# A change to a kernel

A Trainium2 kernel in raw Bass. Each change is traced through the code before it is run; then its result is given, and at the end why.

## The inputs

From the reference program:

~~~python
kernel_name = 'mk_adaln_d1_jaxref_r8_3aa023'
~~~

The reference program's inputs, by name, type and shape:

~~~text
L0_attn_x: float32 [4, 1024, 256]
L0_attn_Wk: float32 [256, 256]
L0_attn_bk: float32 [256]
L0_attn_Wv: float32 [256, 256]
L0_attn_bv: float32 [256]
L0_attn_Wr: float32 [256, 256]
L0_attn_br: float32 [256]
L0_attn_Wo: float32 [256, 256]
L0_attn_bo: float32 [256]
L0_attn_tmk: float32 [1, 1, 256]
L0_attn_tmv: float32 [1, 1, 256]
L0_attn_tmr: float32 [1, 1, 256]
L0_attn_time_decay: float32 [256]
L0_attn_time_first: float32 [256]
L0_ffn_gate_w: float32 [8, 256]
L0_ffn_Wg: float32 [8, 256, 64]
L0_ffn_Wu: float32 [8, 256, 64]
L0_ffn_Wd: float32 [8, 64, 256]
L0_ffn_sWg: float32 [256, 128]
L0_ffn_sWu: float32 [256, 128]
L0_ffn_sWd: float32 [128, 256]
L0_c: float32 [4, 256]
L0_wmod: float32 [256, 1536]
~~~

## The kernel

This version passes the check below. Parts that the changes do not touch are left out, as marked.

~~~python
from collections import namedtuple
from contextlib import ExitStack
import concourse.bass as bass
from concourse import mybir
ALU = mybir.AluOpType
ACT = mybir.ActivationFunctionType
AX = mybir.AxisListType
F32 = mybir.dt.float32
F32R = mybir.dt.float32r
P = 128
B, T, H = 4, 1024, 256
KH = H // P
CH = 512
TT = CH // P
NC = B * T // CH
E, M = 8, 64
NP = E * M // P
NB = NP + 1
EPS = 1e-5
START = -1e30
K, V, R, O = range(4)
NROWS = 18
EXP_SET = "natural_log_exp_and_others"
SILU_SET = "silu_and_others"
Chunk = namedtuple("Chunk", "n batch half")
def chunk(n):
    return Chunk(n, n // 2, n % 2) if 0 <= n < NC else None
def of_chunk(emit):
    def emit_if(c, *args):
        if c:
            emit(c, *args)
    return emit_if
def adaln_rwkv_moe(nc, x, Wk, bk, Wv, bv, Wr, br, Wo, bo, tmk, tmv, tmr, time_decay, time_first,
                   gate_w, Wg, Wu, Wd, sWg, sWu, sWd, cond, wmod, out):
    x_chunks = x.rearrange("b (g t p) h -> (b g) p t h", t=TT, p=P)
    out_chunks = out.rearrange("b (g t p) h -> (b g) p t h", t=TT, p=P)
    with ExitStack() as ctx:
        def sb(name, shape, dt=F32):
            return ctx.enter_context(nc.sbuf_tensor(name, shape, dt))
        def sem(name):
            return ctx.enter_context(nc.semaphore(name))
        ident = sb("ident", [P, P])
        sel = sb("sel", [P, NP, P], F32R)
        prio = sb("prio", [P, TT, E])
        small = sb("small", [P, 3, TT])
        rows = sb("rows", [NROWS, P])
        cond_rows = sb("cond_rows", [2 * B, P])
        cols = sb("cols", [P, NROWS])
        condT = sb("condT", [P, 2 * B])
        decay = sb("decay", [P, KH])
        fall = sb("fall", [P, KH])
        minus_tf = sb("minus_tf", [P, KH])
# ... lines 53 to 58 left out
        WT = sb("WT", [P, 4, KH, H])
# ... lines 60 to 73 left out
        ev = sb("ev", [P, KH, CH])
        tmp = sb("tmp", [P, KH, CH])
        oT = sb("oT", [P, KH, CH])
        yT = sb("yT", [P, KH, CH])
        x1_third = sb("x1_third", [P, TT, H])
        h2_h = sb("h2_h", [P, KH, CH], F32R)
        h2_l = sb("h2_l", [P, KH, CH], F32R)
        rt = sb("rt", [P, 8, TT, E])
        r1 = sb("r1", [P, 7, TT])
        comb = sb("comb", [P, TT, 2 * E], F32R)
        combT = sb("combT", [P, CH], F32R)
        lgT = sb("lgT", [2 * E, CH])
        pool_x = sb("pool_x", [P, 3 * TT * H])
        pool_n = sb("pool_n", [P, 2 * KH * CH])
        pool_g = sb("pool_g", [P, NB * CH])
        act = sb("act", [P, NB, CH])
        wmod_sb = pool_x[:, :].rearrange("p (k q) -> p k q", k=KH)
        x1 = [pool_x[:, h * TT * H:(h + 1) * TT * H].rearrange("p (t h) -> p t h", t=TT) for h in range(2)]
        x1.append(x1_third[:, :, :])
        h2 = pool_x[:, 2 * TT * H:].rearrange("p (k n) -> p k n", k=KH)
        w_nat = act[:, 0:4, :].rearrange("p w (a h) -> p w a h", a=KH)
        num = pool_n[:, 0:KH * CH].rearrange("p (k n) -> p k n", k=KH)
        den = pool_n[:, KH * CH:].rearrange("p (k n) -> p k n", k=KH)
        w_up = pool_g[:, :].rearrange("p (k g n) -> p k g n", k=KH, g=2)
        sg = pool_g[:, :].rearrange("p (e n) -> p e n", e=NB)
        sel_f = tmp[0:2 * E, 0, :].rearrange("p (i n) -> p i n", i=NP)
        rec = arg[:, 0, :, :]
        rw = num
        mm = [ctx.enter_context(nc.psum_tensor(f"mm{i}", [P, CH], F32)) for i in range(4)]
        yo = [ctx.enter_context(nc.psum_tensor(f"yo{i}", [P, CH], F32)) for i in range(2)]
        tp = ctx.enter_context(nc.psum_tensor("tp", [P, CH], F32))
        cb = ctx.enter_context(nc.psum_tensor("cb", [P, CH], F32))
        comb_bank = {1: cb, 2: cb, 3: cb, 4: tp}
        UP_BANK = (0, 1, 2, 3, 0, 3, 0, 1, 2, 0)
        PROJECT_BANK = (1, 2, 3, 1, 2, 3)
        MODS = (0, 1, 3, 4, 2, 5)
        class Norm:
            def __init__(self, name):
                self.stats = sb(f"{name}_stats", [P, TT, 6])
                self.mv = sb(f"{name}_mv", [P, TT, 2])
                self.ve = sb(f"{name}_ve", [P, TT])
                self.rstd = sb(f"{name}_rstd", [P, TT])
# ... lines 116 to 128 left out
        consts_done, ident_done, sel_done = sem("consts_done"), sem("ident_done"), sem("sel_done")
        zeros_done = sem("zeros_done")
# ... lines 131 to 171 left out
        comb_done = sem("comb_done")
        comb_turned = sem("comb_turned")
        combT_done = sem("combT_done")
        comb_mm = sem("comb_mm")
# ... lines 176 to 178 left out
        act_done = sem("act_done")
# ... lines 180 to 187 left out
        ROUTE_STEPS = 18
        N_CONSTS2 = 4
        block = ctx.enter_context(nc.Block())
        def wait(eng, s, value):
            if value > 0:
                eng.wait_ge(s, value)
        @block.sync
        def _(sp):
            def load(c):
                wait(sp, x1_done, 2 * (c.n - 1))
                sp.dma_start(x_in[c.half][:, :, :], x_chunks[c.n]).then_inc(x_loaded[c.half], 16)
            def store(c):
                sp.wait_ge(x2_done, 2 * (c.n + 1))
                sp.dma_start(out_chunks[c.n], x1[c.n % 3][:, :, :]).then_inc(stored[c.n % 3], 16)
            load(chunk(0))
            for kc in range(KH):
                sp.dma_start(wmod_sb[:, kc, 0:2 * H], wmod[kc * P:(kc + 1) * P, 0:2 * H]).then_inc(mod_in, 16)
            for w, src in enumerate((Wk, Wv, Wr)):
                sp.dma_start(w_nat[:, w, :, :], src.rearrange("(a p) h -> p a h", p=P)).then_inc(sq_in[w], 16)
            for r0, src in ((6, bk), (8, bv), (10, br), (14, time_first)):
                sp.dma_start(rows[r0:r0 + KH, :], src).then_inc(rows_in, 16)
            sp.dma_start(rows[16:18, :], bo.rearrange("(a h) -> a h", h=P)).then_inc(rows_in, 16)
            for kc in range(KH):
                sp.dma_start(wmod_sb[:, kc, 2 * H:], wmod[kc * P:(kc + 1) * P, 2 * H:]).then_inc(mod2_in, 16)
            sp.dma_start(w_nat[:, O, :, :], Wo.rearrange("(a p) h -> p a h", p=P)).then_inc(sq_in[O], 16)
            load(chunk(1))
            sp.dma_start(gw[:, :], gate_w).then_inc(gw_in, 16)
            for kc in range(KH):
                for g, (routed, shared) in enumerate(((Wg, sWg), (Wu, sWu))):
                    sp.dma_start(w_up[:, kc, g, P:].rearrange("p (e m) -> p e m", m=M),
                                 routed[:, kc * P:(kc + 1) * P, :].rearrange("e p m -> p e m")).then_inc(up_in, 16)
                    sp.dma_start(w_up[:, kc, g, 0:P], shared[kc * P:(kc + 1) * P, :]).then_inc(up_in, 16)
            sp.dma_start(w_dn[:, 1:, :], Wd.rearrange("(i e) m h -> (e m) i h", e=2)).then_inc(dn_in, 16)
            sp.dma_start(w_dn[:, 0, :], sWd).then_inc(dn_in, 16)
            load(chunk(2))
            for n in range(NC - 1):
                if chunk(n + 3):
                    load(chunk(n + 3))
                store(chunk(n))
            last = chunk(NC - 1)
            for k in range(2):
                sp.wait_ge(x2_done, 2 * last.n + k + 1)
                sp.dma_start(out_chunks[last.n][:, 2 * k:2 * k + 2, :], x1[last.n % 3][:, 2 * k:2 * k + 2, :]
                             ).then_inc(stored[last.n % 3], 16)
            for h in range(3):
                sp.wait_ge(stored[h], 16 * len([n for n in range(NC) if n % 3 == h])
                           + (16 if last.n % 3 == h else 0))
        @block.gpsimd
        def _(pool):
            nc.gpsimd.memset(ident[:, :], 0.0).then_inc(consts_done, 1)
            nc.gpsimd.memset(sel_f[:, :, :], 0.0).then_inc(consts_done, 1)
            nc.gpsimd.memset(small[:, 0, :], EPS).then_inc(consts_done, 1)
            nc.gpsimd.memset(small[:, 1, :], -0.5).then_inc(consts_done, 1)
            nc.gpsimd.memset(small[:, 2, :], 0.0).then_inc(consts_done, 1)
            pool.wait_ge(consts_done, 5)
            nc.gpsimd.affine_select(out=ident[:, :], in_=ident[:, :], compare_op=ALU.not_equal, fill=1.0,
                                    base=0, pattern=[[-1, P]], channel_multiplier=1).then_inc(ident_done, 1)
            for part in range(2):
                wait(pool, sel_done, part)
                nc.gpsimd.affine_select(
                    out=sel_f[:, :, :].rearrange("p i (e m) -> p i e m", m=M),
                    in_=sel_f[:, :, :].rearrange("p i (e m) -> p i e m", m=M),
                    compare_op=ALU.not_equal, fill=1.0, base=-E * part,
                    pattern=[[-2, NP], [-1, 2], [0, M]], channel_multiplier=1).then_inc(sel_done, 1)
            def rstd(norm, c):
                wait(pool, norm.mv_done, TT * (c.n + 1))
                wait(pool, norm.xn_done, TT * c.n)
                nc.gpsimd.tensor_tensor(norm.ve[:, :], norm.mv[:, :, 1], small[:, 0, :], ALU.add
                                        ).then_inc(norm.pool_step, 1)
                pool.wait_ge(norm.pool_step, 3 * c.n + 1)
                nc.gpsimd.tensor_tensor(norm.rstd[:, :], norm.ve[:, :], small[:, 1, :], ALU.pow
                                        ).then_inc(norm.pool_step, 1)
                pool.wait_ge(norm.pool_step, 3 * c.n + 2)
                nc.gpsimd.tensor_tensor(norm.mr[:, :], norm.mv[:, :, 0], norm.rstd[:, :], ALU.mult
                                        ).then_inc(norm.pool_step, 1)
                pool.wait_ge(norm.pool_step, 3 * c.n + 3)
                nc.gpsimd.tensor_tensor(norm.shift[:, :], small[:, 2, :], norm.mr[:, :], ALU.subtract
                                        ).then_inc(norm.rstd_done, 1)
            rstd(norm1, chunk(0))
            rstd(norm1, chunk(1))
            for n in range(NC):
                rstd(norm2, chunk(n))
                if chunk(n + 2):
                    rstd(norm1, chunk(n + 2))
        @block.scalar
        def _(ac):
            def normalise(norm, src, c):
                ac.wait_ge(norm.rstd_done, c.n + 1)
                wait(ac, norm.turned, KH * c.n)
                for t in range(TT):
                    nc.scalar.activation(norm.xn[:, t, :], src[:, t, :], ACT.Identity,
                                         bias=norm.shift[:, t:t + 1], scale=norm.rstd[:, t:t + 1]
                                         ).then_inc(norm.xn_done, 1)
            @of_chunk
            def normalise1(c):
                normalise(norm1, x_in[c.half], c)
            @of_chunk
            def normalise2(c):
                normalise(norm2, x1[c.n % 3], c)
            def mod_of(n, kc, c):
                return modc[:, n, kc, c.batch:c.batch + 1]
            @of_chunk
            def affine1(c, kc):
                src = (tp, cb)[kc] if c.n < 2 else tp
                ac.wait_ge(norm1.turned, KH * c.n + kc + 1)
                wait(ac, mixed_done, 3 * KH * c.n)
                if c.n == 0:
                    ac.wait_ge(modc_done, 2)
# ... lines 296 to 303 left out
            def affine2(c, kc):
                src = (tp, cb)[kc]
                if c.n == 0:
                    ac.wait_ge(modc_done, 4)
                ac.wait_ge(norm2.turned, KH * c.n + kc + 1)
                scale, shift = mod_of(3, kc, c), mod_of(2, kc, c)
                nc.scalar.activation(h2_h[:, kc, :], src[:, :], ACT.Identity, bias=shift, scale=scale)
                nc.scalar.activation(h2[:, kc, :], src[:, :], ACT.Identity, bias=shift, scale=scale
                                     ).then_inc(norm2.h_done, 1)
            @of_chunk
            def add_bias(c, j):
                w, kc = divmod(j, KH)
                ac.wait_ge(kvr_mm, 3 * KH * c.n + j + 1)
                nc.scalar.activation(kv[:, w, kc, :], mm[PROJECT_BANK[j]][:, :], ACT.Identity,
                                     bias=bias_cols[w][:, kc:kc + 1]).then_inc(kv_done, 1)
            @of_chunk
            def part_mix(c, w):
                if w == 0:
                    wait(ac, kvr_mm, 3 * KH * c.n)
                for kc in range(KH):
                    if w == 0:
                        ac.wait_ge(norm1.h_done, KH * c.n + kc + 1)
                    nc.scalar.activation(mixed[:, w, kc, :], hT[c.half][:, kc, 0:CH], ACT.Identity,
                                         scale=rest[:, KH * w + kc:KH * w + kc + 1]).then_inc(part_mixed, 1)
            def fall_of(c, j, h, sign, bias):
                ac.wait_ge(gain_done, KH * c.n + h + 1)
                nc.scalar.activation(arg[:, j, h, :], tmp[:, h, :], ACT.Relu, scale=sign, bias=bias[:, h:h + 1]
                                     ).then_inc(relu_done, 1)
            @of_chunk
            def state_falls(c, h):
                fall_of(c, 1, h, -1.0, decay)
                fall_of(c, 0, h, 1.0, fall)
            @of_chunk
            def state_exponentials(c, h):
                for n, j in enumerate((1, 0)):
                    ac.wait_ge(relu_done, 4 * KH * c.n + 2 * h + n + 1)
                    nc.scalar.activation(arg[:, j, h, :], arg[:, j, h, :], ACT.Exp, scale=-1.0
                                         ).then_inc(exp_done, 1)
            @of_chunk
            def output_falls(c):
                for j, sign, bias in ((2, 1.0, col["tf"]), (3, -1.0, minus_tf)):
                    for h in range(KH):
                        fall_of(c, j, h, sign, bias)
            @of_chunk
            def output_exponential(c, j):
                ac.wait_ge(relu_done, 4 * KH * c.n + KH * (j + 1))
                nc.scalar.activation(arg[:, j, :, :], arg[:, j, :, :], ACT.Exp, scale=-1.0).then_inc(exp_done, 1)
            @of_chunk
            def reciprocal_seed(c):
                ac.wait_ge(den_done, c.n + 1)
                nc.scalar.activation(rec, den, ACT.Ln).then_inc(ln_done, 1)
                ac.wait_ge(ln_done, c.n + 1)
                nc.scalar.activation(rec, rec, ACT.Exp, scale=-1.0).then_inc(rec_done, 1)
            @of_chunk
            def tanh_r(c):
                for kc in range(KH):
                    ac.wait_ge(kvr_mm, 3 * KH * c.n + 2 * KH + kc + 1)
                    nc.scalar.activation(sgm[:, kc, :], mm[PROJECT_BANK[4 + kc]][:, :], ACT.Tanh, scale=0.5,
                                         bias=half_br[:, kc:kc + 1]).then_inc(sgm_done, 1)
            @of_chunk
            def silu(c, e):
                ac.wait_ge(up_mm, 2 * (NB * c.n + e) + 1)
                nc.scalar.activation(sg[:, e, :], mm[UP_BANK[2 * e]][:, :], ACT.Silu).then_inc(silu_done, 1)
            @of_chunk
            def attn_out(c, oc):
                ac.wait_ge(attn_mm, KH * c.n + oc + 1)
                if c.n == 0:
                    ac.wait_ge(gates_done, 1)
                nc.scalar.activation(oT[:, oc, :], yo[oc][:, :], ACT.Identity,
                                     scale=gates[:, 0, oc, c.batch:c.batch + 1],
                                     bias=gate_bo[:, oc, c.batch:c.batch + 1]).then_inc(oT_done, 1)
            @of_chunk
            def down_out(c, oc):
                ac.wait_ge(down_mm, KH * c.n + oc + 1)
                nc.scalar.activation(yT[:, oc, :], yo[oc][:, :], ACT.Identity,
                                     scale=gates[:, 1, oc, c.batch:c.batch + 1]).then_inc(yT_done, 1)
            @of_chunk
            def logits_out(c):
                ac.wait_ge(lgT_mm, c.n + 1)
                nc.scalar.activation(lgT[:, :], cb[0:2 * E, :], ACT.Identity).then_inc(lgT_done, 1)
            @of_chunk
            def gap_out(c):
                ac.wait_ge(gap_done, c.n + 1)
                nc.scalar.activation(r1[:, 3, :], r1[:, 2, :], ACT.Tanh, scale=0.5).then_inc(gap_tanh, 1)
            @of_chunk
            def comb_out(c):
                ac.wait_ge(comb_turned, c.n + 1)
                nc.scalar.activation(combT[0:2 * E, :], cb[0:2 * E, :], ACT.Identity).then_inc(combT_done, 1)
            def split_up(kc):
                ac.wait_ge(up_in, 8 * 16)
                for gu in range(2):
                    nc.scalar.activation(w_up_h[:, kc, gu, :], w_up[:, kc, gu, :], ACT.Identity
                                         ).then_inc(up_hi_done, 1)
            def first_step():
                cur, nxt = chunk(0), chunk(1)
                normalise1(nxt)
                reciprocal_seed(cur)
# ... lines 401 to 424 left out
            def step(n):
# ... lines 426 to 429 left out
                reciprocal_seed(cur)
                affine1(nxt, 0)
                nc.scalar.preload_act_table_set(SILU_SET)
                tanh_r(cur)
                affine1(nxt, 1)
                silu(prev, 0)
                logits_out(prev)
                part_mix(nxt, 0)
                down_out(before, 0)
                down_out(before, 1)
                silu(prev, 1)
                part_mix(nxt, 1)
                part_mix(nxt, 2)
                attn_out(cur, 0)
                attn_out(cur, 1)
                gap_out(prev)
                add_bias(nxt, 0)
                silu(prev, 2)
                add_bias(nxt, 1)
                comb_out(prev)
                state_falls(nxt, 0)
                silu(prev, 3)
                silu(prev, 4)
                nc.scalar.preload_act_table_set(EXP_SET)
                state_exponentials(nxt, 0)
                add_bias(nxt, 2)
                state_falls(nxt, 1)
                state_exponentials(nxt, 1)
# ... lines 458 to 488 left out
            for dst in (gw_hl[:, :, 0:E], gwT[:, :, :]):
                nc.scalar.activation(dst, cb[:, 0:KH * E].rearrange("p (k e) -> p k e", k=KH),
                                     ACT.Identity).then_inc(gwt_done, 1)
            first_step()
            for n in range(1, NC + 2):
                step(n)
        @block.tensor
        def _(pe):
            def turn(norm, c, kc, dst):
                for t in range(TT):
                    last = nc.tensor.transpose(dst[:, t * P:(t + 1) * P], norm.xn[:, t, kc * P:(kc + 1) * P],
                                               ident[:, :])
                last.then_inc(norm.turned, 1)
            @of_chunk
            def turn1(c, kc):
                if kc == 0:
                    pe.wait_ge(norm1.xn_done, TT * (c.n + 1))
                    if c.n >= 2:
                        pe.wait_ge(norm2.h_done, KH * (c.n - 2) + 1)
                elif c.n == 1:
                    pe.wait_ge(gwt_done, 2)
                else:
                    pe.wait_ge(norm1.h_done, KH * c.n + 1)
                turn(norm1, c, kc, cb if kc == 1 and c.n == 1 else tp)
            @of_chunk
            def turn2(c):
                pe.wait_ge(norm2.xn_done, TT * (c.n + 1))
                if c.n:
                    pe.wait_ge(act_done, NP * c.n)
                else:
                    pe.wait_ge(norm1.h_done, KH * 2)
                turn(norm2, c, 0, tp)
                turn(norm2, c, 1, cb)
            @of_chunk
            def project(c, parts):
                for j in parts:
                    w, oc = divmod(j, KH)
                    if oc == 0:
                        pe.wait_ge(mixed_done, 3 * KH * c.n + KH * (w + 1))
                        if c.n == 0:
                            pe.wait_ge(wt_done, w + 1)
                    if j == 5:
                        pe.wait_ge(kv_done, 4 * c.n + 3)
                    elif c.n >= 2:
                        pe.wait_ge(*((prod_done, NB * (c.n - 2) + 1), (silu_done, NB * (c.n - 2) + 2),
                                     (prod_done, NB * (c.n - 2) + 3), (prod_done, NB * (c.n - 2) + 4),
                                     (silu_done, NB * (c.n - 2) + 5))[j])
                    elif j >= 3:
                        pe.wait_ge(kv_done, 4 * c.n + j - 2)
                    elif c.n == 1:
                        pe.wait_ge(*((kv_done, 4), (sgm_done, 1), (sgm_done, 2))[j])
                    for kc in range(KH):
                        last = nc.tensor.matmul(mm[PROJECT_BANK[j]][:, :], WT[:, w, kc, oc * P:(oc + 1) * P],
                                                mixed[:, w, kc, :], start=(kc == 0), stop=(kc == KH - 1))
                    last.then_inc(kvr_mm, 1)
            @of_chunk
            def attn(c):
                pe.wait_ge(rw_done, c.n + 1)
                if c.n == 0:
                    pe.wait_ge(wt_done, 4)
                    pe.wait_ge(gwt_done, 2)
                    pe.wait_ge(gates_done, 1)
                elif c.n == 1:
                    pe.wait_ge(x1_done, 2)
                else:
                    pe.wait_ge(yT_done, KH * (c.n - 1))
                for oc in range(KH):
                    for kc in range(KH):
                        last = nc.tensor.matmul(yo[oc][:, :], WT[:, O, kc, oc * P:(oc + 1) * P], rw[:, kc, :],
                                                start=(kc == 0), stop=(kc == KH - 1))
                    last.then_inc(attn_mm, 1)
            def turn_out(src, dst_done):
                for t in range(TT):
                    for oc in range(KH):
                        at = (t % 2) * H + oc * P
                        last = nc.tensor.transpose(yo[t // 2][:, at:at + P], src[:, oc, t * P:(t + 1) * P],
                                                   ident[:, :])
                    if t % 2:
                        last.then_inc(dst_done, 1)
            @of_chunk
            def turn_attn(c):
                pe.wait_ge(oT_done, KH * (c.n + 1))
                if c.n >= 2:
                    pe.wait_ge(x2_done, 2 * (c.n - 1))
                turn_out(oT, attn_turned)
            @of_chunk
            def logits(c):
                pe.wait_ge(h2lo_done, c.n + 1)
                if c.n == 0:
                    pe.wait_ge(gwt_done, 3)
                for kc in range(KH):
                    nc.tensor.matmul(cb[0:2 * E, :], gw_hl[:, kc, :], h2_h[:, kc, :],
                                     start=(kc == 0), stop=False, skip_group_check=True)
                    last = nc.tensor.matmul(cb[0:E, :], gw_hl[:, kc, 0:E], h2_l[:, kc, :],
                                            start=False, stop=(kc == KH - 1), skip_group_check=True)
                last.then_inc(lgT_mm, 1)
            @of_chunk
            def turn_logits(c):
                pe.wait_ge(lgT_done, c.n + 1)
                if chunk(c.n + 2):
                    pe.wait_ge(norm1.h_done, KH * (c.n + 3))
                for t in range(TT):
                    last = nc.tensor.transpose(tp[:, 2 * E * t:2 * E * (t + 1)], lgT[:, t * P:(t + 1) * P],
                                               ident[0:2 * E, 0:2 * E])
                last.then_inc(logits_mm, 1)
            @of_chunk
            def turn_comb(c):
                pe.wait_ge(comb_done, c.n + 1)
                for t in range(TT):
                    last = nc.tensor.transpose(cb[0:2 * E, t * P:(t + 1) * P], comb[:, t, :].bitcast(F32),
                                               ident[:, :])
                last.then_inc(comb_turned, 1)
            @of_chunk
            def up(c, i):
                e, gu = divmod(i, 2)
                if i == 0:
                    pe.wait_ge(h2lo_done, c.n + 1)
                    if c.n == 0:
                        pe.wait_ge(up_lo_done, 4)
                mine = NB * c.n
                last_of = c.n == NC - 1
                ends = c.n >= NC - 2
                if i == 0:
                    wait(pe, prod_done, mine)
                elif i == 1:
                    pe.wait_ge(*((prod_done, mine - 1) if last_of else (kv_done, 4 * (c.n + 2))))
                elif i == 2:
                    pe.wait_ge(*((silu_done, mine) if last_of else (sgm_done, KH * (c.n + 1) + 1)))
                elif i == 3:
                    pe.wait_ge(*((prod_done, mine - 2) if last_of else (sgm_done, KH * (c.n + 2))))
                elif i == 4:
                    pe.wait_ge(silu_done, mine + 1)
                elif i == 5:
                    pe.wait_ge(prod_done, mine + 2)
                elif i == 6:
                    pe.wait_ge(silu_done, mine + 3)
                elif i == 7:
                    pe.wait_ge(*((prod_done, mine + 1) if ends else (kv_done, 4 * (c.n + 2) + 1)))
                elif i == 8:
                    pe.wait_ge(*((silu_done, mine + 2) if ends else (kv_done, 4 * (c.n + 2) + 2)))
                else:
                    pe.wait_ge(silu_done, mine + 4)
                n = 0
                for w, rhs in ((w_up_h, h2_h), (w_up_h, h2_l), (w_up_l, h2_h)):
                    for kc in range(KH):
                        last = nc.tensor.matmul(mm[UP_BANK[i]][:, :], w[:, kc, gu, e * P:(e + 1) * P],
                                                rhs[:, kc, :], start=(n == 0), stop=(n == 3 * KH - 1))
                        n += 1
                last.then_inc(up_mm, 1)
            @of_chunk
            def spread_comb(c, e):
                if e == 1:
                    pe.wait_ge(combT_done, c.n + 1)
                elif e < 4:
                    pe.wait_ge(act_done, NP * c.n + e - 1)
                nc.tensor.matmul(comb_bank[e][:, :], sel[:, e - 1, :], combT[:, :], start=True, stop=True
                                 ).then_inc(comb_mm, 1)
            @of_chunk
            def down(c, oc):
                if oc == 0:
                    pe.wait_ge(act_done, NP * (c.n + 1))
                    pe.wait_ge(prod_done, NB * (c.n + 1))
                    if c.n == 0:
                        pe.wait_ge(dn_in, 32)
                if c.n == NC - 1:
                    pe.wait_ge(x2_done, 2 * c.n - 1 + oc)
                else:
                    pe.wait_ge(x1_done, 2 * c.n + 3 + oc)
                for e in range(NB):
                    last = nc.tensor.matmul(yo[oc][:, :], w_dn[:, e, oc * P:(oc + 1) * P], act[:, e, :],
                                            start=(e == 0), stop=(e == NB - 1))
                last.then_inc(down_mm, 1)
            @of_chunk
            def turn_down(c):
                pe.wait_ge(yT_done, KH * (c.n + 1))
                if chunk(c.n + 2):
                    pe.wait_ge(oT_done, KH * (c.n + 3))
                turn_out(yT, down_turned)
            def step(n):
# ... lines 668 to 672 left out
                logits(prev)
                up(prev, 2)
                up(prev, 3)
                turn_logits(prev)
                up(prev, 4)
                if n == 0:
                    project(nxt, (0, 1))
                    attn(cur)
                else:
                    attn(cur)
                    project(nxt, (0, 1))
                turn_down(before)
                up(prev, 5)
                up(prev, 6)
                turn_comb(prev)
                up(prev, 7)
                spread_comb(prev, 1)
                up(prev, 8)
                turn_attn(cur)
                spread_comb(prev, 2)
                up(prev, 9)
                spread_comb(prev, 3)
                spread_comb(prev, 4)
                project(nxt, (2, 3, 4, 5))
                down(prev, 0)
                turn2(cur)
                down(prev, 1)
            def modulation(parts):
                for n, q in parts:
                    for oc in range(KH):
                        for kc in range(KH):
                            at = (n * KH + oc) * B
                            last = nc.tensor.matmul(
                                yo[0][:, at:at + B], wmod_sb[:, kc, q * H + oc * P:q * H + (oc + 1) * P],
                                condT[:, :].rearrange("p (b k) -> p k b", k=KH)[:, kc, :],
                                start=(kc == 0), stop=(kc == KH - 1))
                last.then_inc(modc_mm, 1)
            def turn_square(w, dst):
                pe.wait_ge(sq_in[w], 16)
                for kc in range(KH):
                    for oc in range(KH):
                        last = nc.tensor.transpose(dst[:, kc * H + oc * P:kc * H + (oc + 1) * P],
                                                   w_nat[:, w, oc, kc * P:(kc + 1) * P], ident[:, :])
                last.then_inc(w_turned, 1)
            pe.wait_ge(ident_done, 1)
            pe.wait_ge(cond_in, 16)
            nc.tensor.transpose(mm[0][:, 0:2 * B], cond_rows[:, :], ident[0:2 * B, 0:2 * B]).then_inc(cond_turned, 1)
            pe.wait_ge(cond_done, 1)
            pe.wait_ge(mod_in, 2 * 16)
            mods = list(enumerate(MODS))
            modulation(mods[:2])
            pe.wait_ge(rows_in, 9 * 16)
            nc.tensor.transpose(mm[1][:, 0:NROWS], rows[:, :], ident[0:NROWS, 0:NROWS]).then_inc(cols_turned, 1)
            turn_square(K, mm[2])
            pe.wait_ge(norm1.xn_done, TT)
# ... lines 728 to 743 left out
        def _(ve):
            def stats(norm, src, c, ready):
                wait(ve, norm.rstd_done, c.n)
                wait(ve, ready[0], ready[1])
                for t in range(TT):
                    nc.vector.bn_stats(norm.stats[:, t, :], src[:, t, :]).then_inc(norm.bn_done, 1)
                ve.wait_ge(norm.bn_done, TT * (c.n + 1))
                nc.vector.memset(pace[:, :], 0.0)
                for t in range(TT):
                    nc.vector.bn_aggr(norm.mv[:, t, :], norm.stats[:, t, :]).then_inc(norm.mv_done, 1)
            @of_chunk
            def stats1(c):
                stats(norm1, x_in[c.half], c, (x_loaded[c.half], 16 * (c.batch + 1)))
            @of_chunk
            def mix(c, w):
                for kc in range(KH):
                    ve.wait_ge(part_mixed, 3 * KH * c.n + KH * w + kc + 1)
                    nc.vector.scalar_tensor_tensor(
                        out=mixed[:, w, kc, :], in0=hT[c.half][:, kc, 1:CH + 1],
                        scalar=mix_cols[w][:, kc:kc + 1], in1=mixed[:, w, kc, :],
                        op0=ALU.mult, op1=ALU.add).then_inc(mixed_done, 1)
            @of_chunk
            def scan_max(c, h):
# ... lines 767 to 779 left out
                nc.vector.tensor_tensor(tmp[:, h, :], kv[:, K, h, :], state[:, 0, h, 0:CH],
                                        ALU.subtract).then_inc(gain_done, 1)
            e1_out, e2_out = (arg[:, j, :, :] for j in (2, 3))
            v_all, aa_prev, bb_prev = kv[:, V, :, :], state[:, 1, :, 0:CH], state[:, 2, :, 0:CH]
            @of_chunk
            def scan_sums(c, h):
                ve.wait_ge(kv_done, 4 * c.n + KH + h + 1)
                ve.wait_ge(exp_done, 6 * c.n + 2 * h + 1)
                nc.vector.tensor_tensor(ev[:, h, :], arg[:, 1, h, :], kv[:, V, h, :], ALU.mult
                                        ).then_inc(ev_done, 1)
                ve.wait_ge(exp_done, 6 * c.n + 2 * h + 2)
                nc.vector.tensor_tensor_scan(state[:, 2, h, 1:CH + 1], arg[:, 0, h, :], arg[:, 1, h, :],
                                             state[:, 2, h, 0:1], ALU.mult, ALU.add).then_inc(bb_done, 1)
                ve.wait_ge(ev_done, KH * c.n + h + 1)
                nc.vector.tensor_tensor_scan(state[:, 1, h, 1:CH + 1], arg[:, 0, h, :], ev[:, h, :],
                                             state[:, 1, h, 0:1], ALU.mult, ALU.add).then_inc(aa_done, 1)
            @of_chunk
            def out_sums(c, n):
                if n == 0:
                    ve.wait_ge(exp_done, 6 * c.n + 5)
                    ve.wait_ge(bb_done, KH * (c.n + 1))
                    nc.vector.tensor_tensor(den, e1_out, bb_prev, ALU.mult).then_inc(part_done, 1)
                elif n == 1:
                    ve.wait_ge(exp_done, 6 * c.n + 6)
                    ve.wait_ge(part_done, 3 * c.n + 1)
                    nc.vector.tensor_tensor(den, den, e2_out, ALU.add).then_inc(den_done, 1)
                elif n == 2:
                    ve.wait_ge(aa_done, KH * (c.n + 1))
                    wait(ve, attn_mm, KH * c.n)
                    nc.vector.tensor_tensor(num, e1_out, aa_prev, ALU.mult).then_inc(part_done, 1)
                elif n == 3:
                    nc.vector.tensor_tensor(ev[:, :, :], e2_out, v_all, ALU.mult).then_inc(part_done, 1)
                else:
                    ve.wait_ge(part_done, 3 * c.n + 3)
                    nc.vector.tensor_tensor(num, num, ev[:, :, :], ALU.add).then_inc(num_done, 1)
            @of_chunk
            def divide(c, n):
                if n == 0:
                    ve.wait_ge(rec_done, c.n + 1)
                    nc.vector.tensor_tensor(tmp[:, :, :], den, rec, ALU.mult).then_inc(newton_done, 1)
                elif n == 1:
                    ve.wait_ge(num_done, c.n + 1)
                    nc.vector.tensor_tensor(ev[:, :, :], num, rec, ALU.mult).then_inc(newton_done, 1)
                elif n == 2:
                    ve.wait_ge(newton_done, 3 * c.n + 2)
                    nc.vector.scalar_tensor_tensor(out=num, in0=tmp[:, :, :], scalar=2.0, in1=ev[:, :, :],
                                                   op0=ALU.subtract, op1=ALU.mult).then_inc(newton_done, 1)
                else:
                    ve.wait_ge(newton_done, 3 * c.n + 3)
# ... lines 829 to 832 left out
            def residual1(c, k):
                if k == 0:
                    wait(ve, stored[c.n % 3], 16 * (c.n // 3))
                ve.wait_ge(attn_turned, 2 * c.n + k + 1)
                nc.vector.tensor_tensor(
                    x1[c.n % 3][:, 2 * k:2 * k + 2, :], yo[k][:, :].rearrange("p (t h) -> p t h", t=2),
                    x_in[c.half][:, 2 * k:2 * k + 2, :], ALU.add).then_inc(x1_done, 1)
            @of_chunk
            def residual2(c, k):
                ve.wait_ge(down_turned, 2 * c.n + k + 1)
                nc.vector.tensor_tensor(
                    x1[c.n % 3][:, 2 * k:2 * k + 2, :], yo[k][:, :].rearrange("p (t h) -> p t h", t=2),
                    x1[c.n % 3][:, 2 * k:2 * k + 2, :], ALU.add).then_inc(x2_done, 1)
            @of_chunk
            def low_part(c):
                ve.wait_ge(norm2.h_done, KH * (c.n + 1))
                nc.vector.tensor_tensor(h2_l[:, :, :], h2, h2_h[:, :, :].bitcast(F32), ALU.subtract
                                        ).then_inc(h2lo_done, 1)
            @of_chunk
            def route(c, first, end):
# ... lines 853 to 855 left out
                V = nc.vector
                for n in range(first, end):
# ... lines 858 to 878 left out
                    elif n == 8:
                        V.tensor_tensor(gap, v2, v1, ALU.subtract).then_inc(gap_done, 1)
                        ins = V.tensor_tensor(eq, l2, wide(v2), ALU.is_equal)
                    elif n == 9:
# ... lines 883 to 887 left out
                    elif n == 12:
                        ve.wait_ge(gap_tanh, c.n + 1)
                        ins = V.tensor_scalar(w1, th, -0.5, 0.5, ALU.mult, ALU.add)
                    elif n == 13:
                        ins = V.tensor_scalar(w2, th, 0.5, 0.5, ALU.mult, ALU.add)
                    elif n == 14:
                        ins = V.tensor_tensor(w1m, m1, wide(w1), ALU.mult)
                    elif n == 15:
                        ins = V.tensor_tensor(w2m, m2, wide(w2), ALU.mult)
                    elif n == 16:
                        ins = V.tensor_tensor(pr, w1m, w2m, ALU.add)
                    elif n == 17:
                        ins = V.tensor_copy(comb[:, :, 0:E], pr)
                    else:
                        V.tensor_tensor(comb[:, :, E:2 * E], pr, comb[:, :, 0:E].bitcast(F32), ALU.subtract
                                        ).then_inc(comb_done, 1)
                        return
                    ins.then_inc(route_step, 1)
            @of_chunk
            def gate_up(c, e):
                ve.wait_ge(silu_done, NB * c.n + e + 1)
                ve.wait_ge(up_mm, 2 * (NB * c.n + e) + 2)
                if e == 0:
                    wait(ve, down_mm, KH * c.n)
                dst = sg if e else act
                nc.vector.tensor_tensor(dst[:, e, :], mm[UP_BANK[2 * e + 1]][:, :], sg[:, e, :], ALU.mult
                                        ).then_inc(prod_done, 1)
            @of_chunk
            def weigh(c, e):
                ve.wait_ge(comb_mm, NP * c.n + e)
                ve.wait_ge(prod_done, NB * c.n + e + 1)
                nc.vector.tensor_tensor(act[:, e, :], comb_bank[e][:, :], sg[:, e, :], ALU.mult).then_inc(act_done, 1)
            @of_chunk
            def stats2(c):
                stats(norm2, x1[c.n % 3], c, (x1_done, 2 * (c.n + 1)))
            def low_up():
                for kc in range(KH):
                    for gu in range(2):
                        ve.wait_ge(up_hi_done, 2 * kc + gu + 1)
                        nc.vector.tensor_tensor(w_up_l[:, kc, gu, :], w_up[:, kc, gu, :],
                                                w_up_h[:, kc, gu, :].bitcast(F32), ALU.subtract
                                                ).then_inc(up_lo_done, 1)
            def first_step():
# ... lines 931 to 953 left out
            def step(n):
# ... lines 955 to 963 left out
                mix(nxt, 1)
                route(prev, 4, ROUTE_STEPS + 1)
                scan_max(nxt, 0)
                residual2(before, 0)
                residual2(before, 1)
                scan_max(nxt, 1)
                weigh(prev, 1)
                gate_up(prev, 2)
                gate_up(prev, 3)
                weigh(prev, 2)
                residual1(cur, 0)
                residual1(cur, 1)
                stats2(cur)
                mix(nxt, 2)
                gate_up(prev, 4)
                weigh(prev, 3)
                weigh(prev, 4)
                stats1(after)
                scan_sums(nxt, 0)
                scan_sums(nxt, 1)
                out_sums(nxt, 0)
                out_sums(nxt, 1)
                low_part(cur)
                out_sums(nxt, 2)
                out_sums(nxt, 3)
                out_sums(nxt, 4)
            for e in range(E):
                nc.vector.memset(prio[:, :, e], float(E - e))
            nc.vector.memset(hT[0][:, :, 0:1], 0.0)
            nc.vector.memset(sel[:, :, :].bitcast(F32), 0.0).then_inc(zeros_done, 1)
            nc.vector.memset(combT[:, :].bitcast(F32), 0.0).then_inc(zeros_done, 1)
            ve.wait_ge(zeros_done, 2)
            ve.wait_ge(sel_done, 2)
            nc.vector.tensor_copy(sel[0:2 * E, :, :], sel_f[:, :, :])
            stats1(chunk(0))
            ve.wait_ge(norm1.rstd_done, 1)
            for t in range(TT):
                nc.vector.tensor_scalar(norm1.xn[:, t, :], x_in[0][:, t, :], norm1.rstd[:, t:t + 1],
                                        norm1.shift[:, t:t + 1], ALU.mult, ALU.add).then_inc(norm1.xn_done, 1)
            ve.wait_ge(cols_turned, 1)
            nc.vector.tensor_copy(cols[:, :], mm[1][:, 0:NROWS]).then_inc(cols_done, 1)
            ve.wait_ge(cols_done, 1)
            nc.vector.tensor_scalar(rest[:, :], cols[:, 0:3 * KH], -1.0, 1.0, ALU.mult, ALU.add
# ... lines 1007 to 1009 left out
            def modulation(n):
                nc.vector.tensor_scalar(modc[:, n, :, :],
                                        yo[0][:, n * KH * B:(n + 1) * KH * B].rearrange("p (k b) -> p k b", b=B),
                                        float(n % 2), None, ALU.add).then_inc(modc_done, 1)
            def square(w, src):
                ve.wait_ge(w_turned, w + 1)
                nc.vector.tensor_scalar(WT[:, w, :, :], src[:, :].rearrange("p (k h) -> p k h", k=KH),
                                        -0.5 if w == O else 1.0, None, ALU.mult).then_inc(wt_done, 1)
            ve.wait_ge(modc_mm, 1)
            modulation(0)
# ... lines 1020 to 1056 left out
            nc.vector.tensor_tensor(gw_hl[:, :, E:2 * E], gwT[:, :, :], gw_hl[:, :, 0:E].bitcast(F32),
                                    ALU.subtract).then_inc(gwt_done, 1)
            first_step()
            for n in range(1, NC + 2):
                step(n)
_INS = ['L0_attn_x', 'L0_attn_Wk', 'L0_attn_bk', 'L0_attn_Wv', 'L0_attn_bv', 'L0_attn_Wr', 'L0_attn_br',
# ... lines 1063 to 1065 left out
_ROWS = {'L0_attn_bk', 'L0_attn_bv', 'L0_attn_br', 'L0_attn_tmk', 'L0_attn_tmv', 'L0_attn_tmr',
         'L0_attn_time_decay', 'L0_attn_time_first', 'L0_c'}
def kernel(**inputs):
# ... lines 1069 to 1074 left out
    for name in _INS:
# ... lines 1076 to 1079 left out
        args.append(nc.dram_tensor(f"in_{name}_dram", a.shape, _mybir.dt.from_np(a.dtype), kind="ExternalInput").ap())
    out = nc.dram_tensor("out_0_dram", (B, T, H), F32, kind="ExternalOutput").ap()
# ... lines 1082 to 1085 left out
~~~

## The check

Each version is built for the chip and then run in the instruction-level simulator with its race detector on. The run must end, and the outputs must be finite and agree with the reference within bounds. A version can fail by a data race, a semaphore race, a deadlock, NaN or inf, wrong values, a read of memory that it has not written, or a refusal by the build. The simulator fills memory that was never written with NaN and refuses most reads of bytes that still belong to an earlier tile.

## Change 1, to the kernel above

~~~diff
--- before.py
+++ after.py
@@ -20,6 +20,7 @@
 START = -1e30
 K, V, R, O = range(4)
 NROWS = 18
+ROWS = 32
 EXP_SET = "natural_log_exp_and_others"
 SILU_SET = "silu_and_others"
 Chunk = namedtuple("Chunk", "n batch half")
@@ -40,7 +41,7 @@
         def sem(name):
             return ctx.enter_context(nc.semaphore(name))
         ident = sb("ident", [P, P])
-        sel = sb("sel", [P, NP, P], F32R)
+        sel = sb("sel", [2 * ROWS, NP // 2, P], F32R)
         prio = sb("prio", [P, TT, E])
         small = sb("small", [P, 3, TT])
         rows = sb("rows", [NROWS, P])
@@ -80,8 +81,8 @@
         h2_l = sb("h2_l", [P, KH, CH], F32R)
         rt = sb("rt", [P, 8, TT, E])
         r1 = sb("r1", [P, 7, TT])
-        comb = sb("comb", [P, TT, 2 * E], F32R)
-        combT = sb("combT", [P, CH], F32R)
+        comb = sb("comb", [P, TT, 2, ROWS], F32R)
+        combT = sb("combT", [2 * ROWS, CH], F32R)
         lgT = sb("lgT", [2 * E, CH])
         pool_x = sb("pool_x", [P, 3 * TT * H])
         pool_n = sb("pool_n", [P, 2 * KH * CH])
@@ -96,14 +97,14 @@
         den = pool_n[:, KH * CH:].rearrange("p (k n) -> p k n", k=KH)
         w_up = pool_g[:, :].rearrange("p (k g n) -> p k g n", k=KH, g=2)
         sg = pool_g[:, :].rearrange("p (e n) -> p e n", e=NB)
-        sel_f = tmp[0:2 * E, 0, :].rearrange("p (i n) -> p i n", i=NP)
+        sel_f = [tmp[ROWS * k:ROWS * k + 2 * E, 0, :].rearrange("p (i n) -> p i n", i=NP) for k in range(2)]
         rec = arg[:, 0, :, :]
         rw = num
         mm = [ctx.enter_context(nc.psum_tensor(f"mm{i}", [P, CH], F32)) for i in range(4)]
         yo = [ctx.enter_context(nc.psum_tensor(f"yo{i}", [P, CH], F32)) for i in range(2)]
         tp = ctx.enter_context(nc.psum_tensor("tp", [P, CH], F32))
         cb = ctx.enter_context(nc.psum_tensor("cb", [P, CH], F32))
-        comb_bank = {1: cb, 2: cb, 3: cb, 4: tp}
+        comb_bank = {1: cb, 2: tp, 3: cb, 4: tp}
         UP_BANK = (0, 1, 2, 3, 0, 3, 0, 1, 2, 0)
         PROJECT_BANK = (1, 2, 3, 1, 2, 3)
         MODS = (0, 1, 3, 4, 2, 5)
@@ -235,20 +236,22 @@
         @block.gpsimd
         def _(pool):
             nc.gpsimd.memset(ident[:, :], 0.0).then_inc(consts_done, 1)
-            nc.gpsimd.memset(sel_f[:, :, :], 0.0).then_inc(consts_done, 1)
+            for k in range(2):
+                nc.gpsimd.memset(sel_f[k], 0.0).then_inc(consts_done, 1)
             nc.gpsimd.memset(small[:, 0, :], EPS).then_inc(consts_done, 1)
             nc.gpsimd.memset(small[:, 1, :], -0.5).then_inc(consts_done, 1)
             nc.gpsimd.memset(small[:, 2, :], 0.0).then_inc(consts_done, 1)
-            pool.wait_ge(consts_done, 5)
+            pool.wait_ge(consts_done, 6)
             nc.gpsimd.affine_select(out=ident[:, :], in_=ident[:, :], compare_op=ALU.not_equal, fill=1.0,
                                     base=0, pattern=[[-1, P]], channel_multiplier=1).then_inc(ident_done, 1)
             for part in range(2):
-                wait(pool, sel_done, part)
-                nc.gpsimd.affine_select(
-                    out=sel_f[:, :, :].rearrange("p i (e m) -> p i e m", m=M),
-                    in_=sel_f[:, :, :].rearrange("p i (e m) -> p i e m", m=M),
-                    compare_op=ALU.not_equal, fill=1.0, base=-E * part,
-                    pattern=[[-2, NP], [-1, 2], [0, M]], channel_multiplier=1).then_inc(sel_done, 1)
+                wait(pool, sel_done, 2 * part)
+                for k in range(2):
+                    nc.gpsimd.affine_select(
+                        out=sel_f[k].rearrange("p i (e m) -> p i e m", m=M),
+                        in_=sel_f[k].rearrange("p i (e m) -> p i e m", m=M),
+                        compare_op=ALU.not_equal, fill=1.0, base=-E * part,
+                        pattern=[[-2, NP], [-1, 2], [0, M]], channel_multiplier=1).then_inc(sel_done, 1)
             def rstd(norm, c):
                 wait(pool, norm.mv_done, TT * (c.n + 1))
                 wait(pool, norm.xn_done, TT * c.n)
@@ -388,7 +391,7 @@
             @of_chunk
             def comb_out(c):
                 ac.wait_ge(comb_turned, c.n + 1)
-                nc.scalar.activation(combT[0:2 * E, :], cb[0:2 * E, :], ACT.Identity).then_inc(combT_done, 1)
+                nc.scalar.activation(combT[:, :], cb[0:2 * ROWS, :], ACT.Identity).then_inc(combT_done, 1)
             def split_up(kc):
                 ac.wait_ge(up_in, 8 * 16)
                 for gu in range(2):
@@ -436,14 +439,14 @@
                 logits_out(prev)
                 part_mix(nxt, 0)
                 down_out(before, 0)
-                down_out(before, 1)
                 silu(prev, 1)
                 part_mix(nxt, 1)
+                down_out(before, 1)
                 part_mix(nxt, 2)
+                add_bias(nxt, 0)
                 attn_out(cur, 0)
+                gap_out(prev)
                 attn_out(cur, 1)
-                gap_out(prev)
-                add_bias(nxt, 0)
                 silu(prev, 2)
                 add_bias(nxt, 1)
                 comb_out(prev)
@@ -595,8 +598,9 @@
             def turn_comb(c):
                 pe.wait_ge(comb_done, c.n + 1)
                 for t in range(TT):
-                    last = nc.tensor.transpose(cb[0:2 * E, t * P:(t + 1) * P], comb[:, t, :].bitcast(F32),
-                                               ident[:, :])
+                    last = nc.tensor.transpose(
+                        cb[0:2 * ROWS, t * P:(t + 1) * P],
+                        comb[:, t, :, :].rearrange("p k r -> p (k r)").bitcast(F32), ident[:, :])
                 last.then_inc(comb_turned, 1)
             @of_chunk
             def up(c, i):
@@ -636,13 +640,15 @@
                         n += 1
                 last.then_inc(up_mm, 1)
             @of_chunk
-            def spread_comb(c, e):
-                if e == 1:
+            def spread_comb(c, i):
+                if i == 0:
                     pe.wait_ge(combT_done, c.n + 1)
-                elif e < 4:
-                    pe.wait_ge(act_done, NP * c.n + e - 1)
-                nc.tensor.matmul(comb_bank[e][:, :], sel[:, e - 1, :], combT[:, :], start=True, stop=True
-                                 ).then_inc(comb_mm, 1)
+                else:
+                    pe.wait_ge(act_done, NP * c.n + 2)
+                for k in range(2):
+                    nc.tensor.matmul(comb_bank[2 * i + k + 1][:, :], sel[ROWS * k:ROWS * (k + 1), i, :],
+                                     combT[ROWS * k:ROWS * (k + 1), :], start=True, stop=True
+                                     ).then_inc(comb_mm, 1)
             @of_chunk
             def down(c, oc):
                 if oc == 0:
@@ -681,19 +687,18 @@
                 else:
                     attn(cur)
                     project(nxt, (0, 1))
+                up(prev, 5)
                 turn_down(before)
-                up(prev, 5)
                 up(prev, 6)
                 turn_comb(prev)
                 up(prev, 7)
-                spread_comb(prev, 1)
+                spread_comb(prev, 0)
                 up(prev, 8)
                 turn_attn(cur)
-                spread_comb(prev, 2)
+                project(nxt, (2,))
                 up(prev, 9)
-                spread_comb(prev, 3)
-                spread_comb(prev, 4)
-                project(nxt, (2, 3, 4, 5))
+                spread_comb(prev, 1)
+                project(nxt, (3, 4, 5))
                 down(prev, 0)
                 turn2(cur)
                 down(prev, 1)
@@ -897,10 +902,10 @@
                     elif n == 16:
                         ins = V.tensor_tensor(pr, w1m, w2m, ALU.add)
                     elif n == 17:
-                        ins = V.tensor_copy(comb[:, :, 0:E], pr)
+                        ins = V.tensor_copy(comb[:, :, :, 0:E], pr.unsqueeze(2).to_broadcast([P, TT, 2, E]))
                     else:
-                        V.tensor_tensor(comb[:, :, E:2 * E], pr, comb[:, :, 0:E].bitcast(F32), ALU.subtract
-                                        ).then_inc(comb_done, 1)
+                        V.tensor_tensor(comb[:, :, :, E:2 * E], pr.unsqueeze(2).to_broadcast([P, TT, 2, E]),
+                                        comb[:, :, :, 0:E].bitcast(F32), ALU.subtract).then_inc(comb_done, 1)
                         return
                     ins.then_inc(route_step, 1)
             @of_chunk
@@ -914,7 +919,7 @@
                                         ).then_inc(prod_done, 1)
             @of_chunk
             def weigh(c, e):
-                ve.wait_ge(comb_mm, NP * c.n + e)
+                ve.wait_ge(comb_mm, NP * c.n + (2 if e < 3 else 4))
                 ve.wait_ge(prod_done, NB * c.n + e + 1)
                 nc.vector.tensor_tensor(act[:, e, :], comb_bank[e][:, :], sg[:, e, :], ALU.mult).then_inc(act_done, 1)
             @of_chunk
@@ -970,15 +975,15 @@
                 weigh(prev, 1)
                 gate_up(prev, 2)
                 gate_up(prev, 3)
-                weigh(prev, 2)
                 residual1(cur, 0)
                 residual1(cur, 1)
+                weigh(prev, 2)
                 stats2(cur)
                 mix(nxt, 2)
                 gate_up(prev, 4)
                 weigh(prev, 3)
+                stats1(after)
                 weigh(prev, 4)
-                stats1(after)
                 scan_sums(nxt, 0)
                 scan_sums(nxt, 1)
                 out_sums(nxt, 0)
@@ -991,10 +996,12 @@
                 nc.vector.memset(prio[:, :, e], float(E - e))
             nc.vector.memset(hT[0][:, :, 0:1], 0.0)
             nc.vector.memset(sel[:, :, :].bitcast(F32), 0.0).then_inc(zeros_done, 1)
-            nc.vector.memset(combT[:, :].bitcast(F32), 0.0).then_inc(zeros_done, 1)
+            nc.vector.memset(comb[:, :, :, :].bitcast(F32), 0.0).then_inc(zeros_done, 1)
             ve.wait_ge(zeros_done, 2)
-            ve.wait_ge(sel_done, 2)
-            nc.vector.tensor_copy(sel[0:2 * E, :, :], sel_f[:, :, :])
+            ve.wait_ge(sel_done, 4)
+            for k in range(2):
+                for i in range(NP // 2):
+                    nc.vector.tensor_copy(sel[ROWS * k:ROWS * k + 2 * E, i, :], sel_f[k][:, 2 * i + k, :])
             stats1(chunk(0))
             ve.wait_ge(norm1.rstd_done, 1)
             for t in range(TT):
~~~

### Trace

1. Hunks in order.
- `ROWS = 32` is added.
- `sel` becomes [64, 2, 128]; `comb` becomes [128, 4, 2, 32]; `combT` becomes [64, 512].
- `sel_f` becomes two views of `tmp`, partitions 0-15 and 32-47; `comb_bank[2]` moves from `cb` to `tp`.
- Pool: two memsets, `consts_done` wait 6; four `affine_select`, `sel_done` waits 0 and 2.
- `comb_out` copies 64 partitions of `cb`.
- ACT step: `down_out(before, 1)` later; `add_bias(nxt, 0)` before `attn_out`; `gap_out` between the two `attn_out`.
- `turn_comb` writes `cb[0:64]`.
- `spread_comb(c, i)` issues two K=32 matmuls per call, with new waits.
- PE step: `up(prev, 5)` before `turn_down`; `project(nxt, (2,))` before `up(prev, 9)`.
- `route` 17 and 18 write both copies through a broadcast.
- `weigh` waits `comb_mm` 2 or 4; `weigh(prev, 2)` and `weigh(prev, 4)` move later.
- DVE start: zeroes `comb` in place of `combT`, waits `sel_done` 4, four copies into `sel`.

2. Pool counts. Memsets: ident 1, `sel_f` 2, `small` 3, total 6, matching the wait. `sel_done`: part 0 gives 2, part 1 waits for 2 and brings it to 4; DVE waits for 4. The two selects of one part touch partitions 0-15 and 32-47, disjoint. Each view starts on a quadrant boundary. Whether the channel index of `affine_select` counts from the view's first partition, the Trainium skill does not say; the values in `sel_f[1]` depend on it, and that stays open as a possible later fault.

3. Values of `sel`. `sel[32k:32k+16, i, :]` takes `sel_f[k][:, 2i+k, :]`. Matmul (i, k) writes `comb_bank[2i+k+1]` with old selector index e-1 = 2i+k: (0,0) e=1 `cb`, (0,1) e=2 `tp`, (1,0) e=3 `cb`, (1,1) e=4 `tp`. Rows 16-31 and 48-63 of `sel` keep the memset's zero, ordered by `zeros_done` 2. The mapping agrees with `weigh`.

4. Written bytes. `comb` is zeroed whole, `route` fills columns 0-15 of each k, so the transpose reads 64 written columns per t and fills `cb[0:64, t*128:(t+1)*128]`. `comb_out` writes all 64 rows of `combT`, so its dropped memset leaves nothing unwritten. The two row tiles of a call, at partitions 0 and 32, write different tensors, `cb` and `tp`; the Trainium skill, "PSUM — Partial Sum Buffer", forbids only different row tiles in one bank at once.

5. Is `tp` free at `spread_comb(prev, 0)`? Its last reader before that is the early `route` step on the turned logits (lines partly left out). The chain `comb_done`, `turn_comb`, `comb_turned`, `comb_out`, `combT_done` lies behind `route`, and i == 0 waits `combT_done` c.n + 1. That wait also covers the read of `cb` by `comb_out`. For i == 1, `act_done` 4n + 2 means `weigh` 1 (`cb`) and 2 (`tp`) completed. `turn2` waits `act_done` NP * c.n, which for cur = prev + 1 is 4(prev+1), all four weighs. `comb_mm` still rises by 4 per chunk: chunk 0 waits 2, 2, 4, 4; chunk 7 waits 30, 30, 32, 32.

6. Deadlock among the new orders, for a middle step.
- PE `up(prev, 5)` needs `prod_done` mine + 2, `gate_up(prev, 1)`; it is not in the printed DVE step, so it stands in the left-out lines ahead of `mix(nxt, 1)`.
- ACT `add_bias(nxt, 0)` needs `project` j=0, which needs `mix(nxt, 0)` and `prod_done` mine + 1; PE's `attn(cur)` ahead of it needs `yT_done`, and both `down_out` precede `add_bias` on ACT.
- `turn_down(before)` needs `oT_done` from both `attn_out(cur)`, which precede `silu(prev, 2)` and need only `attn_mm`.
- `gap_out` needs `route` step 8, behind `mix(nxt, 1)` and `turn_logits`, both earlier on their queues.
- `weigh(prev, 1)` needs `spread_comb(prev, 0)`, behind `up(prev, 7)` (`kv_done` from `add_bias(nxt, 0)`) and `comb_out`.
- `spread_comb(prev, 1)` needs `weigh(prev, 2)`, behind `residual1`, which needs `turn_attn`, earlier on PE, and `gate_up(prev, 3)`, needing `silu(prev, 3)` and `up` 7. `silu(prev, 3)` follows `state_falls(nxt, 0)`, needing `scan_max(nxt, 0)`, earlier on DVE.
- `gate_up(prev, 4)` needs `up` 9, which precedes `spread_comb(prev, 1)`.
No cycle forms in the printed lines.

7. The moved `project(nxt, (2,))`. j=2 gives w=1, oc=0, bank `PROJECT_BANK[2]` = `mm[3]`. Who used `mm[3]` last? `UP_BANK` = (0,1,2,3,0,3,0,1,2,0): i=3 and i=5 write it; i=5 is read by `gate_up(prev, 2)` through `UP_BANK[5]`. The wait for j=2 is `prod_done, NB*(c.n-2) + 3`; with nxt.n - 2 = prev.n that is the third product, `gate_up(prev, 2)`. For nxt = 2 the value is 3, for nxt = 7 it is 28. The write into `mm[3]` is closed. `mixed_done` 6n + 4 covers `mix(nxt, 1)`.

8. What j=2 releases: `add_bias(nxt, 2)` writes `kv[:, V, 0]` after `kvr_mm` 6n + 3. The last readers of V for cur are `scan_sums` and `out_sums(…, 3)` of the previous step; `mixed_done` from the later `mix(nxt, 1)` is the only DVE signal needed, and `out_sums` 4 waited `part_done` 3n + 3 before it. Closed. On ACT it follows `silu(prev, 4)` and reads `mm[3]` while PE runs `up` 9 into `mm[0]`, another bank. j=5 reuses `mm[3]` after `kv_done` 4n + 3.

9. `yo` under the ACT reorder. `attn(cur)` waits `yT_done` KH*(cur-1): for cur = 2 that is 2, both `down_out` of chunk 0, so the later `down_out(before, 1)` is still waited for. `turn_down` waits both `oT_done`. `up(prev, 5)` touches `mm[3]` only, under its own wait. `kv_done` and `silu_done` keep their increment order. `down(prev, 0)` waits `act_done` 4(n+1), covering the later `weigh(prev, 4)`.

10. Rewrites across chunks. `comb_out` of chunk n+1 overwrites `combT`; it waits `comb_turned`, an increment on a PE instruction issued after the spread matmuls of chunk n, and `turn2` between them waited for all four weighs, hence `comb_mm` 4(n+1). `comb` is rewritten by `route` after `weigh` of the earlier chunk passed its `comb_mm` wait. `cb` after the spread is reached by `turn2` under the same `act_done` wait.

11. Legality. New operands are float32r matmuls with 32 contraction rows, one pair starting at partition 32 for both operands, output at partition 0 with 128 columns; "TensorE: Matmul & The Clock Gate" gives row tiles at 0/32/64/96 matching the operand start. On float32r in a row tile the Trainium skill does not say. The broadcast copies are 4-dim SBUF patterns, both inputs starting at partition 0. SBUF growth is under 1 KiB per partition: `comb` +768 bytes, `sel` -1024 bytes.

12. Weighing. Counts, banks and queue orders close in the printed lines; the heads of the three `step` functions and both `first_step` are left out. The riskiest new access is the early write of `tp` by `spread_comb(prev, 0)` and its rewrite at i == 1, closed by `pe.wait_ge(combT_done, c.n + 1)` and `pe.wait_ge(act_done, NP * c.n + 2)`. Open possibilities are a refusal of the row-tiled float32r matmul and wrong values in `sel_f[1]`; no printed line makes either certain. The version is expected to pass.

Verdict before the run: it passes the check (chance of passing: 66 in 100).

### Result

The version failed with a data race.

~~~text
RaceCondition: Serialization hazard (Pool instruction with Q7 core 2 writing SBUF partitions 32-47 then Pool instruction with Q7 core 0 writing SBUF partitions 32-47): the earlier instruction is Pool instruction #5 and engine Pool is only synchronized with Pool instructions through #4 when the current instruction issues; two Q7 cores both reading, or both writing, the same 16 SBUF partitions at the same time can corrupt data and hang the Pool engine (seen on trn2 hardware). Make the Pool engine wait for the earlier instruction's completion before it issues the current one.
Earlier instruction:
I-113 :  PL Memset out=[dt.float32@ident_set:[[128, 128], [1, 128]]] mode=Const constant=0  update:S[consts_done]++1
Current instruction:
I-115 :  PL Memset out=[dt.float32@tmp_set+32768:[[1024, 16], [1, 512]]] mode=Const constant=0  update:S[consts_done]++1
~~~

## Trying a fix

The message pairs Pool memset I-113 on `ident` with I-115 on `tmp`. I-113 starts at partition 0, so Q7 core 2 serves partitions 32-47. I-115 is `nc.gpsimd.memset(sel_f[k], 0.0)` at k = 1; its view starts at partition 32, so core 0 serves the same 16. Program order does not order two cores, and the first wait, `pool.wait_ge(consts_done, 6)`, comes later. Giving `sel_f` a view at `ROWS * k` set this off. The same slip is printed twice more: the `small` memsets use core 2 right behind I-115, and the `ident` `affine_select` uses core 2 while the k = 1 select uses core 0. A repair that keeps both views needs a completed wait or an explicit drain at each crossing. Moving the `small` memsets ahead of the `sel_f` pair lets one wait for 4 cover both memset crossings; `ident_done` 1 covers the selects.

~~~diff
--- before.py
+++ after.py
@@ -237,12 +237,14 @@
         def _(pool):
             nc.gpsimd.memset(ident[:, :], 0.0).then_inc(consts_done, 1)
-            for k in range(2):
-                nc.gpsimd.memset(sel_f[k], 0.0).then_inc(consts_done, 1)
             nc.gpsimd.memset(small[:, 0, :], EPS).then_inc(consts_done, 1)
             nc.gpsimd.memset(small[:, 1, :], -0.5).then_inc(consts_done, 1)
             nc.gpsimd.memset(small[:, 2, :], 0.0).then_inc(consts_done, 1)
+            pool.wait_ge(consts_done, 4)
+            for k in range(2):
+                nc.gpsimd.memset(sel_f[k], 0.0).then_inc(consts_done, 1)
             pool.wait_ge(consts_done, 6)
             nc.gpsimd.affine_select(out=ident[:, :], in_=ident[:, :], compare_op=ALU.not_equal, fill=1.0,
                                     base=0, pattern=[[-1, P]], channel_multiplier=1).then_inc(ident_done, 1)
+            pool.wait_ge(ident_done, 1)
             for part in range(2):
                 wait(pool, sel_done, 2 * part)
~~~

Four memsets finish before the `sel_f` pair, the count still ends at 6, and the `ident` select finishes before any select from partition 32. The first `rstd` is ordered through DVE, which waits `sel_done` 4 before it raises `mv_done`. The waits count only earlier Pool work, so no cycle arises. Left at risk are the channel index of the view at partition 32, the row-tiled matmuls and the reordered steps, which the early stop hid. A pass is more likely than not. Chance of passing: 77 in 100.

The patched version passed the check.

The run confirms that the patched version passes the simulator's check; it was not run on a chip. The two waits cure the hazard and keep both `sel_f` views and the two-row-tile spread. They order slightly more than the hazard needs: the k = 0 memset and first select wait too, although both start at partition 0. No run tested the `ident_done` hunk, or the move of the `small` memsets, alone.

## Why change 1 failed

Two Q7 cores must not both write, or both read, the same 16 partitions at once, even in different tensors. The rule comes from the message; the Trainium skill, "GPSIMD Engine Reference", agrees that consecutive Pool instructions are no barrier between cores. Before the change `sel_f` and its unwaited neighbours all started at partition 0, so each group of 16 partitions kept one core. On trn2 such a meeting has been seen to corrupt data and hang the engine; whether the cores meet depends on timing.

The trace in hindsight. Step 2 went wrong. It reduced the memsets to a count, "total 6, matching the wait", and compared only the two views with each other: "partitions 0-15 and 32-47, disjoint". It assumed that disjoint bytes make unwaited Pool neighbours safe, and never set `sel_f[1]` against the 128-partition `ident` memset two instructions earlier. The printed code showed a Pool operand starting off partition 0 for the first time, with no wait since `ident`. Step 12 repeated the omission: it called the early write of `tp` the riskiest new access and listed no Pool hazard among its open possibilities.

The numbers of steps 5, 7 and 11 recount correctly. Neither open possibility of step 12 came about: the patched version keeps the row-tiled float32r matmuls, which the build accepted, and `sel_f[1]` with its bases unchanged, and its outputs agreed with the reference. In the simulator, then, the channel index of `affine_select` counts from the view's first partition.

To carry over. When a change gives a GPSIMD compute instruction an operand with another start partition, or moves or drops a wait or reorders instructions where start partitions differ, list the Pool instructions, before and after it, that write the same 16 partitions where it writes, or read them where it reads, in any tensor. Check that a completion wait or an explicit drain stands between any two of them that different cores serve there. Disjoint bytes and a matching semaphore count do not close this.
